# A change to a kernel

A Trainium2 kernel in raw Bass. Each change is traced through the code before it is run; then its result is given, and at the end why.

## The inputs

The reference program's inputs, by name, type and shape:

~~~text
x: float32 [4, 256, 256]
ctx_1024: float32 [4, 256, 128]
L0_xattn_in_proj_w: float32 [256, 128]
L0_xattn_conv_w: float32 [256, 1, 4]
L0_xattn_conv_b: float32 [256]
L0_xattn_x_proj_w: float32 [40, 256]
L0_xattn_dt_proj_w: float32 [256, 8]
L0_xattn_dt_proj_b: float32 [256]
L0_xattn_A_log: float32 [256, 16]
L0_xattn_D: float32 [256]
L0_ffn_router_w: float32 [64, 256]
L0_ffn_w_gate: float32 [64, 128, 256]
L0_ffn_w_up: float32 [64, 128, 256]
L0_ffn_w_down: float32 [64, 256, 128]
~~~

## The kernel

This version passes the check below. Parts that the changes do not touch are left out, as marked.

~~~python
from contextlib import ExitStack
import numpy as np
import concourse.bass as bass
from concourse import mybir
F32 = mybir.dt.float32
BF16 = mybir.dt.bfloat16
U32 = mybir.dt.uint32
U16 = mybir.dt.uint16
ALU = mybir.AluOpType
ACT = mybir.ActivationFunctionType
AX_X = mybir.AxisListType.X
P = 128
NB, L, DM, DI = 4, 256, 128, 256
H = 256
NS, KC, R = 16, 4, 8
E, TOPK, I = 64, 8, 128
C2 = DI // P
T = NB * L
NT = T // P
HN = NS // 2
STEPS = NB * C2 * 2
# ... lines 22 to 29 stand in the diff
SLOTS = E * CAP
OVER = SLOTS + E * T
KEY = 1 << 17
SPARE = T
WROW = 2 * C2 * I + H
# ... lines 35 to 37 left out
def consts():
    one = 0x3F80
    sel = np.zeros((96, 2 * NS, P), np.uint16)
# ... lines 41 to 44 left out
    tri = np.triu(ones, 1)
# ... lines 46 to 48 left out
    return {
        "c_sel": sel.reshape(96, -1),
        "c_tri": np.concatenate([tri, ones], 1),
        "c_ident": np.eye(P, dtype=np.float32),
        "c_place": np.ascontiguousarray(np.stack([over, base], 1).reshape(P, -1)),
    }
def program(nc, d, out):
    with ExitStack() as ctx:
        def sb(name, shape, dt=F32):
            return ctx.enter_context(nc.sbuf_tensor(name, shape, dt))
        def sem(name):
            return ctx.enter_context(nc.semaphore(name))
# ... lines 61 to 66 stand in the diff
        tri = sb("tri", [P, 2, P], BF16)
        ident = sb("ident", [P, P])
        place = sb("place", [P, 2, C2 * E])
        ctx_pad = sb("ctx_pad", [P, NB, L + KC - 1])
        in_proj = sb("in_proj", [P, C2, DM])
        vecs = sb("vecs", [P, C2, KC + 3 + NS])
        xp_w = sb("xp_w", [P, C2, 104])
        dt_w = sb("dt_w", [104, DI])
        rt_w = sb("rt_w", [P, C2, E])
        scaled = sb("scaled", [P, C2, KC, DM])
        conv_w = sb("conv_w", [P, C2, KC, P])
        a_exp = sb("a_exp", [P, C2, NS])
        a_neg = sb("a_neg", [P, C2, NS])
        x_sb = sb("x_sb", [P, NT, H])
        x2 = sb("x2", [P, NT, H])
        rows = sb("rows", [P, NT, ROW])
        hT = sb("hT", [P, C2, L])
        fill = sb("fill", [HALF, 2, ROW])
        u = sb("u", [P, NB, C2, L])
        bc = sb("bc", [96, NB, L], BF16)
        bc_rest = sb("bc_rest", [96, L])
        dt_low = sb("dt_low", [104, NB, L])
        dt_pos = sb("dt_pos", [P, C2, L])
        dt_abs = sb("dt_abs", [P, C2, L])
        dt_e = sb("dt_e", [P, C2, L])
        dt_ln = sb("dt_ln", [P, C2, L])
        dt_t = sb("dt_t", [P, C2, L])
        dt = sb("dt", [P, 2, C2, L])
        du = sb("du", [P, 2, C2, L])
# ... lines 96 to 100 left out
        mv = sb("mv", [P, NT, 2])
        var = sb("var", [P, NT, 1])
        rstd = sb("rstd", [P, NT, 1])
        newton = sb("newton", [P, NT, 1])
        nmr = sb("nmr", [P, NT, 1])
# ... lines 106 to 108 left out
        mv2 = sb("mv2", [P, C2, 2])
        rstd2 = sb("rstd2", [P, C2, 1])
        nmr2 = sb("nmr2", [P, C2, 1])
        var2 = sb("var2", [P, C2, 1])
        newton2 = sb("newton2", [P, C2, 1])
# ... lines 114 to 136 left out
        TH = T // 2
        hT_all = c_sb[:].rearrange("p a n l -> p (a n l)")[:, 0:C2 * T].rearrange("p (c t) -> p c t", c=C2)
        sg_all = c_sb[:].rearrange("p a n l -> p (a n l)")[:, C2 * T:C2 * T + T].rearrange("p (q t) -> p q t", q=2)
        mid_all = c_sb[:].rearrange("p a n l -> p (a n l)")[:, C2 * T + T:C2 * T + 2 * T].rearrange(
            "p (q t) -> p q t", q=2)
        w_tok = sb("w_tok", [P, 2, NT])
        back = [dA[:, q].rearrange("p n l -> p (n l)").rearrange("p (s t h) -> p s t h", s=2, h=H)
                for q in range(2)]
        s_ctx, s_small, s_const, s_x = (sem(n) for n in ("s_ctx", "s_small", "s_const", "s_x"))
        fill_made, fill_done = sem("fill_made"), sem("fill_done")
        id_made = sem("id_made")
        edges = sem("edges")
        dve_seq = sem("dve_seq")
        scaled_ready, taps_ready, conv_w_ready = sem("scaled_ready"), sem("taps_ready"), sem("conv_w_ready")
        act_seq, a_ready, s_ident = sem("act_seq"), sem("a_ready"), sem("s_ident")
        xc_ready, u_ready = sem("xc_ready"), sem("u_ready")
        xdbl_ready, low_ready, bc_ready, dtv_ready = (
            sem(n) for n in ("xdbl_ready", "low_ready", "bc_ready", "dtv_ready"))
        act_soft, soft_used, soft_ready, pool_seq, dt_ready = (
            sem(n) for n in ("act_soft", "soft_used", "soft_ready", "pool_seq", "dt_ready"))
        dA_ready, scan_done = sem("dA_ready"), sem("scan_done")
        b_ready, b_used, c_ready, c_copied = sem("b_ready"), sem("b_used"), sem("c_ready"), sem("c_copied")
        hc_pool, hc_dve, y_added = sem("hc_pool"), sem("hc_dve"), sem("y_added")
        z_stats, gz_ready = sem("z_stats"), sem("gz_ready")
# ... lines 161 to 168 stand in the diff
        weights_ready = sem("weights_ready")
        sent = sem("sent")
        count_ready, flag_ready = sem("count_ready"), sem("flag_ready")
        w_loaded = [sem(f"w_loaded{i}") for i in range(RING)]
        xs_loaded = [sem(f"xs_loaded{i}") for i in range(RING)]
        added = [sem(f"added{i}") for i in range(RING)]
        xT_psum, xT_ready, gu_ready, sg_ready, mid_ready, y_ready, y_scaled, ws_ready = (
            sem(n) for n in ("xT_psum", "xT_ready", "gu_ready", "sg_ready", "mid_ready", "y_ready", "y_scaled", "ws_ready"))
        s_back, total_ready, s_out = [sem(f"s_back{i}") for i in range(2)], sem("total_ready"), sem("s_out")
        dn_w = [sem(f"dn_w{i}") for i in range(2)]
        dn_tp, dn_t, dn_wt, dn_g, dn_s, dn_m, dn_y, dn_acc = (
            sem(n) for n in ("dn_tp", "dn_t", "dn_wt", "dn_g", "dn_s", "dn_m", "dn_y", "dn_acc"))
        CB, DTB, DD, AL = KC, KC + 1, KC + 2, KC + 3
# ... lines 182 to 184 left out
        x_rows = d["x"].rearrange("b l h -> (b l) h").rearrange("(t p) h -> p t h", p=P)
# ... lines 186 to 188 left out
        @block.sync
        def _(sp):
            for name, tile in (("in_proj", in_proj), ("vecs", vecs)):
                sp.dma_start(tile[:], d[name]).then_inc(s_small, 16)
            sp.dma_start(ctx_pad[:], d["ctxT"]).then_inc(s_ctx, 16)
            sp.dma_start(ident[:], d["c_ident"]).then_inc(s_ident, 16)
            sp.dma_start(x_sb[:], x_rows).then_inc(s_x, 16)
            sp.dma_start(xp_w[:], d["xp_w"]).then_inc(s_const, 16)
            sp.dma_start(dt_w[96:104, :], d["dt_wT"]).then_inc(s_const, 16)
            sp.dma_start(sel[:].bitcast(U16), d["c_sel"].rearrange("k (j m) -> k j m", m=P)).then_inc(s_const, 16)
            sp.dma_start(rt_w[:], d["rt_w"]).then_inc(s_const, 16)
            sp.dma_start(tri[:].bitcast(U16), d["c_tri"].rearrange("p (a m) -> p a m", a=2)).then_inc(s_const, 16)
            sp.dma_start(place[:], d["c_place"].rearrange("p (a m) -> p a m", a=2)).then_inc(s_const, 16)
            sp.wait_ge(fill_made, 2)
            for q in range(4):
                n = E // 4
                src = fill[:].rearrange("p j f -> p (j f)").unsqueeze(1).to_broadcast([HALF, n, 2 * ROW])
                sp.dma_start(slot_view[q * n:(q + 1) * n].rearrange("e p j f -> p e (j f)"),
                             src).then_inc(fill_done, 16)
            for s in range(2):
                sp.dma_start(sums[s].rearrange("(r p) h -> p r h", p=64),
                             fill[0:64, 0, 0:H].unsqueeze(1).to_broadcast([64, (T + CAP) // 64, H]),
                             ).then_inc(fill_done, 16)
            for i in range(RING):
                sp.dma_start(w_ring[:, i, :], expert_w[i]).then_inc(w_loaded[i], 16)
            sp.wait_ge(flag_ready, 1)
# ... lines 215 to 231 left out
            with sp.Else():
# ... lines 233 to 246 left out
                for i in range(RING):
                    sp.wait_ge(added[i], 32 * (E // RING))
                for q in range(2):
                    for s in range(2):
                        src = sums[s][q * (T // 2):(q + 1) * (T // 2), :].rearrange("(t p) h -> p t h", p=P)
                        sp.dma_start(back[q][:, s], src).then_inc(s_back[q], 16)
                for q in range(2):
                    sp.wait_ge(total_ready, q + 1)
                    sp.dma_start(out_rows[:, q * (NT // 2):(q + 1) * (NT // 2), :],
                                 x2[:, q * (NT // 2):(q + 1) * (NT // 2), :]).then_inc(s_out, 16)
                sp.wait_ge(s_out, 32)
        @block.tensor
# ... lines 259 to 277 stand in the diff
                mm.then_inc(xdbl_ready, 1)
            def prep_dt(b):
# ... lines 280 to 334 stand in the diff
                                          yg[:, c, lc * P:(lc + 1) * P], ident[:])
                mm.then_inc(yT_ready, 1)
            def turn_h(b):
                pe.wait_ge(h_ready, b + 1)
                for lc in range(C2):
                    for c in range(C2):
                        mm = pe.transpose(ps_post[:, c * L + lc * P:c * L + (lc + 1) * P],
                                          rows[:, 2 * b + lc, c * P:(c + 1) * P], ident[:])
# ... lines 343 to 348 stand in the diff
                                       hT[:, c, lc * P:(lc + 1) * P], rt_w[:, c, :],
                                       start=(c == 0), stop=(c == C2 - 1))
                mm.then_inc(logits_ready, 1)
            def ranks(b):
                pe.wait_ge(mask_ready, b + 1)
                strict, ones = tri[:, 0, :], tri[:, 1, :]
                for lc in range(C2):
                    o = ps_post[:, 256 + lc * E:256 + (lc + 1) * E]
                    pe.matmul(o, strict, mask[:, lc, :], start=True, stop=False)
                    mm = pe.matmul(o, ones, seen[:], start=False, stop=(lc == 0))
                    if lc:
                        mm = pe.matmul(o, ones, mask[:, 0, :], start=False, stop=True)
                mm.then_inc(rank_ready, 1)
            pe.wait_ge(scaled_ready, 2)
            pe.wait_ge(s_ident, 16)
            for c in range(C2):
                for k in range(KC):
                    mm = pe.transpose(ps[:, 6 + c, k * P:(k + 1) * P], scaled[:, c, k, :], ident[:])
# ... lines 367 to 403 stand in the diff
            ranks(NB - 1)
            pe.wait_ge(place_ready, NB)
            pe.matmul(ps_post[:, 0:E], tri[:, 1, :], seen[:], start=True, stop=True).then_inc(count_ready, 1)
            def turn(e, i, g):
# ... lines 408 to 410 left out
                for j in range(2):
                    for c in range(C2):
                        mm = pe.transpose(ps[:, i % 2, c * CAP + j * HALF:c * CAP + (j + 1) * HALF],
                                          xs[:, i, j, c * P:(c + 1) * P], ident[0:HALF, 0:HALF])
                mm.then_inc(xT_psum, 1)
            def gate_up(e, i, g):
# ... lines 417 to 420 left out
                for m in range(2):
                    for c in range(C2):
                        w = w_ring[:, i, (m * C2 + c) * I:(m * C2 + c + 1) * I]
                        mm = pe.matmul(ps[:, 2 + i % 2, m * 256:m * 256 + CAP], w, xT[:, i % 2, c, :],
                                       start=(c == 0), stop=(c == C2 - 1))
                mm.then_inc(gu_ready, 1)
            def down(e, i, g):
# ... lines 428 to 430 left out
                for j in range(2):
                    mm = pe.matmul(ps[0:HALF, 4 + i % 2, j * H:(j + 1) * H],
# ... lines 433 to 437 left out
            with pe.If(overflow):
# ... lines 439 to 445 left out
                def dense_expert(e, i, g):
                    pe.wait_ge(dn_w[i], 16 * (g + 1))
                    for q in range(2):
                        if not (isinstance(e, int) and e == 0):
                            pe.wait_ge(dn_m, 2 * e + q - 1)
                        for m in range(2):
                            for c in range(C2):
                                w = w_ring[:, i, (m * C2 + c) * I:(m * C2 + c + 1) * I]
                                mm = pe.matmul(ps[:, 2 * q + m, :], w, hT_all[:, c, q * TH:(q + 1) * TH],
                                               start=(c == 0), stop=(c == C2 - 1))
                        mm.then_inc(dn_g, 1)
                    for q in range(2):
# ... lines 458 to 460 left out
                        for t in range(NT // 2):
                            mm = pe.matmul(ps[:, 4 + 2 * q + t // 2, t % 2 * H:(t % 2 + 1) * H],
# ... lines 463 to 487 left out
        def _(act):
            def copy_c(b, n0, n1):
                for g in range(n0, n1):
                    if g == 0 and b >= 2:
                        act.wait_ge(hc_pool, SPB * (b - 1))
# ... lines 493 to 502 stand in the diff
            def silu_z(b):
                if b == 0:
                    act.wait_ge(z_stats, 1)
                for c in range(C2):
                    t = 2 * b + c
                    last = act.activation(gz[:, b, c, :], x_sb[:, t, :], ACT.Silu, bias=nmr[:, t, :],
                                          scale=rstd[:, t, :])
                last.then_inc(gz_ready, 1)
            def prep_low(b):
                act.wait_ge(xdbl_ready, b + 1)
                act.activation(dt_low[96:96 + R, b, :], ps[96:96 + R, XDBL_BANK[b], 0:L],
                               ACT.Copy).then_inc(low_ready, 1)
            def prep_soft(b):
                act.wait_ge(dtv_ready, b + 1)
                if b >= 1:
                    act.wait_ge(dt_ready, 2 * b)
                src = ps[:, 0, :] if b == 0 else ps_prep
                for c in range(C2):
                    last = act.activation(dt_abs[:, c, :], src[:, c * L:(c + 1) * L], ACT.Abs,
                                          bias=vecs[:, c, DTB:DTB + 1])
                last.then_inc(act_soft, 1)
                for c in range(C2):
                    last = act.activation(dt_pos[:, c, :], src[:, c * L:(c + 1) * L], ACT.Relu,
                                          bias=vecs[:, c, DTB:DTB + 1])
                last.then_inc(soft_used, 1)
                act.wait_ge(act_soft, 2 * b + 1)
# ... lines 529 to 535 stand in the diff
                    act.wait_ge(edges, 1)
# ... lines 537 to 610 stand in the diff
                if not (isinstance(e, int) and e < 2):
                    act.wait_ge(mid_ready, e - 1)
                act.activation(sg[:, i % 2, :], ps[:, 2 + i % 2, 0:CAP], ACT.Silu).then_inc(sg_ready, 1)
            def scale_y(e, i, g):
# ... lines 615 to 618 left out
                for j in range(2):
                    last = act.activation(y_sb[:, i, j, :], ps[0:HALF, 4 + i % 2, j * H:(j + 1) * H],
# ... lines 621 to 645 left out
        @block.gpsimd
        def _(pool):
            pool.iota(fill[:, :, ROW - 1].bitcast(U32), [[1, 2]], base=SPARE, channel_multiplier=2).then_inc(fill_made, 1)
# ... lines 649 to 659 stand in the diff
                pool.wait_ge(dt_ready, 2 * b + 1)
                pool.tensor_tensor(du[:, b % 2], dt[:, b % 2], u[:, b], ALU.mult).then_inc(dt_ready, 1)
            def times_c(s):
                b, c, h = step_of(s)
                pool.wait_ge(scan_done, s + 1)
                pool.wait_ge(c_copied, b * HN + (h + 1) * HN // 2)
                n = pool_states(s)
                a = hs[:, s % 2, HN - n:HN, :]
                pool.tensor_tensor(a, a, c_sb[:, b % 2, (h + 1) * HN - n:(h + 1) * HN, :],
                                   ALU.mult).then_inc(hc_pool, 1)
            def send(b, lo, hi):
                if lo == 0:
                    pool.wait_ge(place_ready, b + 1)
                    pool.wait_ge(weights_ready, b + 1)
                    if b == 0:
                        pool.wait_ge(fill_done, 16 * 6)
                        pool.wait_ge(id_made, 2)
                for k in range(lo, hi):
                    t = 2 * b + k // TOPK
                    pool.indirect_dma_start(
# ... lines 680 to 697 stand in the diff
            def add_rows(e, i, g):
                pool.wait_ge(y_scaled, e + 1)
                if i >= 2:
                    pool.wait_ge(added[i - 2], 32 * (g + 1))
                elif not (isinstance(g, int) and g == 0):
# ... lines 703 to 705 left out
                pool.tensor_tensor(tick[:, 1:2], tick[:, 0:1], tick[:, 0:1], ALU.add).then_inc(ticked, 1)
# ... lines 707 to 720 left out
        def _(dve):
            seq = [0]
            def link(ins):
                ins.then_inc(dve_seq, 1)
                seq[0] += 1
                dve.wait_ge(dve_seq, seq[0])
            def one_plus(b):
# ... lines 728 to 734 stand in the diff
                src = ps[0:96, XDBL_BANK[b], 0:L]
                link(dve.tensor_copy(s, src))
                link(dve.tensor_tensor(bc_rest[:], src, s, ALU.subtract))
                dve.tensor_copy(s[32:64], bc_rest[32:64])
                link(dve.tensor_copy(s[64:96], bc_rest[64:96]))
                dve.tensor_tensor(s[64:96], bc_rest[64:96], s[64:96], ALU.subtract).then_inc(bc_ready, 1)
            def stats(src, st, mv, var):
                for c in range(src.shape[1]):
                    ins = dve.bn_stats(st[:, c, :], src[:, c, :])
                link(ins)
                for c in range(src.shape[1]):
                    ins = dve.bn_aggr(mv[:, c, :], st[:, c, :])
                link(ins)
                return dve.tensor_scalar(var[:], mv[:, :, 1:2], LN_EPS, None, ALU.add)
            def scales(mv, var, rstd, newton, nmr):
                link(dve.tensor_tensor(newton[:], rstd[:], rstd[:], ALU.mult))
                link(dve.tensor_tensor(newton[:], newton[:], var[:], ALU.mult))
# ... lines 752 to 758 stand in the diff
                    dve.wait_ge(b_ready, 2 * s + q + 1)
                    ins = dve.tensor_tensor(
# ... lines 761 to 766 stand in the diff
                    dve.wait_ge(y_added, s - 1)
                dve.tensor_tensor_scan(
                    hs[:, s % 2].rearrange("p n l -> p (n l)"), dA[:, s % 2].rearrange("p n l -> p (n l)"),
                    dBu[:].rearrange("p n l -> p (n l)"), 0.0, ALU.mult, ALU.add).then_inc(scan_done, 1)
            def times_c(s):
                b, c, h = step_of(s)
                dve.wait_ge(scan_done, s + 1)
                dve.wait_ge(c_copied, b * HN + (h + 1) * HN // 2)
                n = pool_states(s)
                a = hs[:, s % 2, 0:HN - n, :]
                dve.tensor_tensor(a, a, c_sb[:, b % 2, h * HN:(h + 1) * HN - n, :],
                                  ALU.mult).then_inc(hc_dve, 1)
            def gated(b):
                dve.wait_ge(y_added, SPB * (b + 1))
                for c in range(C2):
                    ins = dve.scalar_tensor_tensor(yg[:, c, :], u[:, b, c, :], vecs[:, c, DD:DD + 1],
                                                   ps_y[:, c * L:(c + 1) * L], ALU.mult, ALU.add)
                link(ins)
                dve.wait_ge(gz_ready, b + 1)
                dve.tensor_tensor(yg[:], yg[:], gz[:, b], ALU.mult).then_inc(yg_ready, 1)
            def residual(b):
                dve.wait_ge(yT_ready, b + 1)
# ... lines 789 to 800 stand in the diff
                    dve.wait_ge(ex_ready, b)
                dve.tensor_reduce(neg_max[:], ps_post[:, 0:C2 * E].rearrange("p (t e) -> p t e", e=E), AX_X,
                                  ALU.max, negate=True).then_inc(max_ready, 1)
            def choose(b):
                dve.wait_ge(ex_ready, b + 1)
                for t in range(C2):
                    ins = dve.max(top[:, t, :], ex[:, t, :])
                link(ins)
                for t in range(C2):
                    ins = dve.match_replace(rest[:, t, :], top[:, t, :], ex[:, t, :], -1.0)
                link(ins)
                if b >= 1:
                    dve.wait_ge(rank_ready, b)
                dve.tensor_scalar(mask[:], rest[:], 0.0, None, ALU.is_lt).then_inc(mask_ready, 1)
                link(dve.reciprocal(inv_sum[:], ex_sum[:]))
                dve.wait_ge(mask_ready, b + 1)
                for t in range(C2):
                    ins = dve.scalar_tensor_tensor(rows[:, 2 * b + t, H:H + E], ex[:, t, :], inv_sum[:, t:t + 1],
                                                   mask[:, t, :], ALU.mult, ALU.mult)
                ins.then_inc(weights_ready, 1)
            def places(b):
# ... lines 822 to 834 left out
                dve.tensor_scalar(slot_of[:, 2 * b:2 * b + 2, :], key_top[:], -1.0, float(KEY), ALU.mult,
                                  ALU.add).then_inc(place_ready, 1)
            dve.memset(fill[:, :, 0:ROW - 1], 0.0).then_inc(fill_made, 1)
            dve.memset(dA[:, :, :, 0:1], 0.0).then_inc(edges, 1)
            link(dve.memset(seen[:], 0.0))
            dve.wait_ge(s_small, 32)
            for c in range(C2):
                for k in range(KC):
                    ins = dve.tensor_scalar(scaled[:, c, k, :], in_proj[:, c, :], vecs[:, c, k:k + 1], None,
                                            ALU.mult)
# ... lines 845 to 878 stand in the diff
            dve.wait_ge(count_ready, 1)
            link(dve.tensor_reduce(count[:], ps_post[:, 0:E], AX_X, ALU.max))
            dve.tensor_scalar(flag[:], count[:], float(CAP), None, ALU.is_gt).then_inc(flag_ready, 1)
            def copy_rows(e, i, g):
# ... lines 883 to 885 left out
                dve.tensor_copy(xT[:, i % 2], ps[:, i % 2, 0:C2 * CAP].rearrange("p (c s) -> p c s", c=C2)
# ... lines 887 to 899 left out
            with dve.If(overflow):
# ... lines 901 to 904 left out
                def dense_sums(e, i):
# ... lines 906 to 916 left out
                    for q in range(2):
# ... lines 918 to 920 left out
                        for t in range(NT // 2):
                            tile = x2[:, q * NT // 2 + t, :]
                            k = q * NT // 2 + t
                            ins = dve.scalar_tensor_tensor(
# ... lines 925 to 954 left out
    bc = xp[:, R:]
# ... lines 956 to 983 left out
~~~

## The check

Each version is built for the chip and then run in the instruction-level simulator with its race detector on. The run must end, and the outputs must be finite and agree with the reference within bounds. A version can fail by a data race, a semaphore race, a deadlock, NaN or inf, wrong values, a read of memory that it has not written, or a refusal by the build. The simulator fills memory that was never written with NaN and refuses most reads of bytes that still belong to an earlier tile.

## Change 1, to the kernel above

~~~diff
--- before.py
+++ after.py
@@ -22,8 +22,8 @@
 SPB = C2 * 2
 LN_EPS = 1e-5
 C_GROUPS = (0, 1, 3, 6, NS // 2)
-CONV_BANK = (4, 5, 2, 3)
-XDBL_BANK = (6, 7, 5, 6)
+CONV_BANK = (4, 7, 6, 5)
+XDBL_BANK = (6, 7, 6, 5)
 CAP = 192
 HALF = CAP // 2
 ROW = H + E + 1
@@ -61,6 +61,8 @@
         ps = ctx.enter_context(nc.psum_tensor("ps", [P, 8, 512], F32))
         ps_b = [ps[:, 2 * q:2 * q + 2, :].rearrange("p a f -> p (a f)") for q in range(2)]
         ps_c, ps_y, ps_prep, ps_post = (ps[:, k, :] for k in (4, 5, 6, 7))
+        def c_bank(b, g):
+            return ps_prep if b >= 1 and g % 2 else ps_c
         slots = nc.dram_tensor("slots", (OVER, ROW), F32, kind="Internal").ap()
         sums = [nc.dram_tensor(f"sums{q}", (T + CAP, H), F32, kind="Internal").ap() for q in range(2)]
         sel = sb("sel", [96, 2 * NS, P], BF16)
@@ -161,8 +163,8 @@
         e1_ready = sem("e1_ready")
         z_var, z_root, x2_var, x2_root = (
             sem(n) for n in ("z_var", "z_root", "x2_var", "x2_root"))
-        yg_ready, yT_ready, x2_stats, h_ready, hT_psum, hT_ready, logits_ready = (
-            sem(n) for n in ("yg_ready", "yT_ready", "x2_stats", "h_ready", "hT_psum", "hT_ready", "logits_ready"))
+        yg_ready, yT_ready, h_ready, hT_psum, hT_ready, logits_ready = (
+            sem(n) for n in ("yg_ready", "yT_ready", "h_ready", "hT_psum", "hT_ready", "logits_ready"))
         max_ready, ex_ready, mask_ready, rank_ready, rank_used, place_ready = (
             sem(n) for n in ("max_ready", "ex_ready", "mask_ready", "rank_ready", "rank_used", "place_ready"))
         ticked = sem("ticked")
@@ -259,19 +261,18 @@
         def _(pe):
             def bank_of(b):
                 return ps[:, CONV_BANK[b], :]
-            def prep_x(b):
-                for c in range(C2):
-                    for k in range(KC):
-                        mm = pe.matmul(bank_of(b)[:, c * L:(c + 1) * L], conv_w[:, c, k, :],
-                                       ctx_pad[:, b, k:k + L], start=(k == 0), stop=(k == KC - 1))
+            def prep_x(b, c):
+                if b == 2 and c == 0:
+                    pe.wait_ge(bc_ready, 1)
+                    pe.wait_ge(low_ready, 1)
+                for k in range(KC):
+                    mm = pe.matmul(bank_of(b)[:, c * L:(c + 1) * L], conv_w[:, c, k, :],
+                                   ctx_pad[:, b, k:k + L], start=(k == 0), stop=(k == KC - 1))
                 mm.then_inc(xc_ready, 1)
             def prep_bc(b):
                 pe.wait_ge(u_ready, b + 1)
                 if b == 0:
-                    pe.wait_ge(s_const, 16 * 6)
-                if b == 3:
-                    pe.wait_ge(bc_ready, 1)
-                    pe.wait_ge(low_ready, 1)
+                    pe.wait_ge(s_const, 16 * 2)
                 o = ps[0:104, XDBL_BANK[b], 0:L]
                 for c in range(C2):
                     mm = pe.matmul(o, xp_w[:, c, :], u[:, b, c, :], start=(c == 0), stop=(c == C2 - 1))
@@ -280,55 +281,61 @@
                 if b == 0:
                     pe.wait_ge(low_ready, 1)
                 elif b == 1:
-                    pe.wait_ge(low_ready, NB)
-                    pe.wait_ge(bc_ready, NB)
+                    pe.wait_ge(low_ready, 3)
+                    pe.wait_ge(bc_ready, 3)
+                else:
+                    pe.wait_ge(c_copied, b * HN)
                 o = ps[:, 0, :] if b == 0 else ps_prep
                 for c in range(C2):
                     mm = pe.matmul(o[:, c * L:(c + 1) * L], dt_w[96:96 + R, c * P:(c + 1) * P],
                                    dt_low[96:96 + R, b, :], start=True, stop=True)
                 mm.then_inc(dtv_ready, 1)
-            def spread_b(s):
+            def spread_b(s, q):
                 b, c, h = step_of(s)
                 pe.wait_ge(bc_ready, b + 1)
-                for q in range(2):
-                    if s >= 1:
-                        pe.wait_ge(b_used, 2 * (s - 1) + q + 1)
-                    elif q == 0:
-                        pe.wait_ge(soft_used, 1)
-                    else:
-                        pe.wait_ge(u_ready, NB)
-                    for k in range(4):
-                        mm = pe.matmul(ps_b[q][:, k * L:(k + 1) * L], sel[:, h * HN + 4 * q + k, :],
-                                       bc[:, b, :], start=True, stop=True)
-                    mm.then_inc(b_ready, 1)
+                if s >= 1:
+                    pe.wait_ge(b_used, 2 * (s - 1) + q + 1)
+                elif q == 0:
+                    pe.wait_ge(soft_used, 1)
+                for k in range(4):
+                    mm = pe.matmul(ps_b[q][:, k * L:(k + 1) * L], sel[:, h * HN + 4 * q + k, :],
+                                   bc[:, b, :], start=True, stop=True)
+                mm.then_inc(b_ready, 1)
             def spread_c(b, n0, n1):
                 for g in range(n0, n1):
-                    if b * HN + g >= 1:
-                        pe.wait_ge(c_copied, b * HN + g)
+                    pe.wait_ge(bc_ready, b + 1)
+                    if b == 0 and g >= 1:
+                        pe.wait_ge(c_copied, g)
+                    elif b >= 1:
+                        pe.wait_ge(c_copied, b * HN + max(g - 1, 0))
+                        if g == 1:
+                            pe.wait_ge(soft_used, b + 1)
                     for k in range(2):
-                        mm = pe.matmul(ps_c[:, k * L:(k + 1) * L], sel[:, NS + 2 * g + k, :],
+                        mm = pe.matmul(c_bank(b, g)[:, k * L:(k + 1) * L], sel[:, NS + 2 * g + k, :],
                                        bc[:, b, :], start=True, stop=True)
                     mm.then_inc(c_ready, 1)
-            def add_states(s):
+            def add_states(s, half):
                 b, c, h = step_of(s)
-                if s == 0:
-                    pe.wait_ge(bc_ready, 3)
-                    pe.wait_ge(low_ready, 3)
-                if c == 0 and h == 0 and b >= 1:
-                    pe.wait_ge(yg_ready, b)
-                pe.wait_ge(hc_pool, s + 1)
-                pe.wait_ge(hc_dve, s + 1)
-                for n in range(HN):
+                if half == 0:
+                    if s == 0:
+                        pe.wait_ge(bc_ready, 4)
+                        pe.wait_ge(low_ready, 4)
+                    if c == 0 and h == 0 and b >= 1:
+                        pe.wait_ge(yg_ready, b)
+                    pe.wait_ge(hc_pool, s + 1)
+                    pe.wait_ge(hc_dve, s + 1)
+                for n in range(half * HN // 2, (half + 1) * HN // 2):
                     mm = pe.matmul(ps_y[:, c * L:(c + 1) * L], ident[:], hs[:, s % 2, n, :],
                                    start=(h == 0 and n == 0), stop=(h == 1 and n == HN - 1))
-                mm.then_inc(y_added, 1)
+                if half == 1:
+                    mm.then_inc(y_added, 1)
             def turn_y(b):
                 pe.wait_ge(yg_ready, b + 1)
                 if b >= 1:
                     pe.wait_ge(rank_used, b)
                 else:
-                    pe.wait_ge(low_ready, NB)
-                    pe.wait_ge(bc_ready, NB)
+                    pe.wait_ge(low_ready, 2)
+                    pe.wait_ge(bc_ready, 2)
                 for c in range(C2):
                     for lc in range(C2):
                         mm = pe.transpose(ps_post[:, lc * H + c * P:lc * H + (c + 1) * P],
@@ -343,6 +350,8 @@
                 mm.then_inc(hT_psum, 1)
             def router(b):
                 pe.wait_ge(hT_ready, b + 1)
+                if b == 0:
+                    pe.wait_ge(s_const, 16 * 6)
                 for lc in range(C2):
                     for c in range(C2):
                         mm = pe.matmul(ps_post[:, lc * E:(lc + 1) * E],
@@ -367,37 +376,45 @@
                 mm.then_inc(taps_ready, 1)
             pe.wait_ge(conv_w_ready, 2)
             pe.wait_ge(s_ctx, 16)
-            prep_x(0)
-            prep_x(1)
+            for c in range(C2):
+                prep_x(0, c)
             prep_bc(0)
-            prep_x(2)
-            prep_x(3)
             prep_dt(0)
+            spread_b(0, 0)
+            spread_b(0, 1)
+            pe.wait_ge(u_ready, 1)
+            for b in range(1, NB):
+                for c in range(C2):
+                    spread_c(0, 2 * b + c - 2, 2 * b + c - 1)
+                    prep_x(b, c)
+            spread_c(0, 6, 8)
             for b in range(1, NB):
                 prep_bc(b)
-            spread_b(0)
-            pe.wait_ge(u_ready, 1)
-            spread_c(0, 0, HN)
             for s in range(STEPS):
                 b, c, h = step_of(s)
                 k = s % SPB
+                if b >= 1 and k == 1:
+                    turn_y(b - 1)
+                if b >= 1 and k == 2:
+                    turn_h(b - 1)
+                if s >= 1:
+                    add_states(s - 1, 0)
                 if s + 1 < STEPS:
-                    spread_b(s + 1)
+                    spread_b(s + 1, 0)
+                if s >= 1:
+                    add_states(s - 1, 1)
+                if s + 1 < STEPS:
+                    spread_b(s + 1, 1)
                 if k == 0 and b + 1 < NB:
                     prep_dt(b + 1)
+                if b >= 1 and k == 2:
+                    router(b - 1)
+                if b >= 1 and k == 3:
+                    ranks(b - 1)
                 if b + 1 < NB:
-                    spread_c(b + 1, C_GROUPS[k], C_GROUPS[k] + 1 if k else 0)
-                if b >= 1 and k == 1:
-                    turn_h(b - 1)
-                if b >= 1 and k == 2:
-                    ranks(b - 1)
-                add_states(s)
-                if b >= 1 and k == 0:
-                    turn_y(b - 1)
-                if b >= 1 and k == 1:
-                    router(b - 1)
-                if b + 1 < NB:
-                    spread_c(b + 1, C_GROUPS[k] + 1 if k else 0, C_GROUPS[k + 1])
+                    spread_c(b + 1, C_GROUPS[k], C_GROUPS[k + 1])
+            for half in range(2):
+                add_states(STEPS - 1, half)
             turn_y(NB - 1)
             turn_h(NB - 1)
             router(NB - 1)
@@ -493,10 +510,10 @@
                         act.wait_ge(hc_dve, SPB * (b - 1))
                     act.wait_ge(c_ready, b * HN + g + 1)
                     act.activation(c_sb[:, b % 2, 2 * g:2 * g + 2, :].rearrange("p n l -> p (n l)"),
-                                   ps_c, ACT.Copy).then_inc(c_copied, 1)
+                                   c_bank(b, g), ACT.Copy).then_inc(c_copied, 1)
             def silu_u(b):
-                act.wait_ge(xc_ready, b + 1)
                 for c in range(C2):
+                    act.wait_ge(xc_ready, C2 * b + c + 1)
                     last = act.activation(u[:, b, c, :], ps[:, CONV_BANK[b], c * L:(c + 1) * L], ACT.Silu,
                                           bias=vecs[:, c, CB:CB + 1])
                 last.then_inc(u_ready, 1)
@@ -529,7 +546,7 @@
                 act.activation(dt_e[:], dt_abs[:], ACT.Exp, scale=-1.0).then_inc(act_soft, 1)
                 act.wait_ge(act_soft, 2 * b + 2)
                 act.activation(dt_ln[:], dt_e[:], ACT.Ln, bias=1.0).then_inc(soft_ready, 1)
-            def decay(s):
+            def decay(s, n0=0, n1=HN):
                 b, c, h = step_of(s)
                 act.wait_ge(dt_ready, 2 * b + 1)
                 if s == 0:
@@ -537,74 +554,65 @@
                     act.wait_ge(a_ready, 1)
                 if s >= 2:
                     act.wait_ge(scan_done, s - 1)
-                for n in range(HN):
+                for n in range(n0, n1):
                     last = act.activation(dA[:, s % 2, n, 1:L], dt[:, b % 2, c, 1:L], ACT.Exp,
                                           scale=a_neg[:, c, h * HN + n:h * HN + n + 1])
-                last.then_inc(dA_ready, 1)
+                if n1 == HN:
+                    last.then_inc(dA_ready, 1)
             def root(var, rstd, ready, done, b):
                 act.wait_ge(ready, b + 1)
                 act.activation(rstd[:], var[:], ACT.Ln).then_inc(done, 1)
                 act.wait_ge(done, 2 * b + 1)
                 act.activation(rstd[:], rstd[:], ACT.Exp, scale=-0.5).then_inc(done, 1)
-            def norm_h(b):
-                act.wait_ge(x2_stats, b + 1)
-                for lc in range(C2):
-                    last = act.activation(rows[:, 2 * b + lc, 0:H], x2[:, 2 * b + lc, :], ACT.Identity,
-                                          bias=nmr2[:, lc, :], scale=rstd2[:, lc, :])
-                last.then_inc(h_ready, 1)
-                act.wait_ge(hT_psum, b + 1)
-                act.activation(hT[:], ps_post.rearrange("p (c l) -> p c l", c=C2),
-                               ACT.Copy).then_inc(hT_ready, 1)
             def exp_router(b):
                 act.wait_ge(max_ready, b + 1)
                 for lc in range(C2):
                     last = act.activation(ex[:, lc, :], ps_post[:, lc * E:(lc + 1) * E], ACT.Exp,
                                           bias=neg_max[:, lc:lc + 1], accum_out=ex_sum[:, lc:lc + 1])
                 last.then_inc(ex_ready, 1)
+            act.preload_act_table_set("silu_and_others")
+            for c in range(C2):
+                act.wait_ge(taps_ready, c + 1)
+                act.activation(conv_w[:, c].rearrange("p k m -> p (k m)"), ps[:, 6 + c, :],
+                               ACT.Copy).then_inc(conv_w_ready, 1)
+            silu_u(0)
+            prep_low(0)
             act.preload_act_table_set("natural_log_exp_and_others")
             act.wait_ge(s_small, 32)
             act.activation(a_exp[:], vecs[:, :, AL:AL + NS], ACT.Exp).then_inc(act_seq, 1)
             act.wait_ge(act_seq, 1)
             act.activation(a_neg[:], a_exp[:], ACT.Copy, scale=-1.0).then_inc(a_ready, 1)
-            for c in range(C2):
-                act.wait_ge(taps_ready, c + 1)
-                act.activation(conv_w[:, c].rearrange("p k m -> p (k m)"), ps[:, 6 + c, :],
-                               ACT.Copy).then_inc(conv_w_ready, 1)
+            prep_soft(0)
+            copy_c(0, 0, 1)
+            decay(0)
+            copy_c(0, 1, 4)
             root(var, rstd, z_var, z_root, 0)
+            decay(1, 0, HN // 2)
+            copy_c(0, 4, 6)
+            decay(1, HN // 2, HN)
+            copy_c(0, 6, 8)
             act.preload_act_table_set("silu_and_others")
-            silu_u(0)
-            prep_low(0)
             for b in range(1, NB):
                 silu_u(b)
+            for b in range(1, NB):
+                prep_low(b)
             for b in range(NB):
                 silu_z(b)
             act.preload_act_table_set("natural_log_exp_and_others")
-            prep_soft(0)
-            for b in range(1, NB):
-                prep_low(b)
-            copy_c(0, 0, 2)
-            decay(0)
-            copy_c(0, 2, HN)
             for s in range(STEPS):
                 b, c, h = step_of(s)
                 k = s % SPB
-                if s + 1 < STEPS and k < 3:
+                if b >= 1 and k == 3:
+                    exp_router(b - 1)
+                if 1 <= s < STEPS - 1:
                     decay(s + 1)
-                if b + 1 < NB:
-                    copy_c(b + 1, C_GROUPS[k], C_GROUPS[k] + 1 if k else 0)
+                if b >= 1 and k == 1:
+                    root(var2, rstd2, x2_var, x2_root, b - 1)
                 if k == 0 and b + 1 < NB:
                     prep_soft(b + 1)
-                if b >= 1 and k == 0:
-                    root(var2, rstd2, x2_var, x2_root, b - 1)
-                if b >= 1 and k == 1:
-                    norm_h(b - 1)
-                    exp_router(b - 1)
                 if b + 1 < NB:
-                    copy_c(b + 1, C_GROUPS[k] + 1 if k else 0, C_GROUPS[k + 1])
-                if s + 1 < STEPS and k == 3:
-                    decay(s + 1)
+                    copy_c(b + 1, C_GROUPS[k], C_GROUPS[k + 1])
             root(var2, rstd2, x2_var, x2_root, NB - 1)
-            norm_h(NB - 1)
             exp_router(NB - 1)
             def silu_gate(e, i, g):
                 act.wait_ge(gu_ready, e + 1)
@@ -649,11 +657,11 @@
             pool.iota(rows[:, :, ROW - 1].bitcast(U32), [[P, NT]], base=0, channel_multiplier=1).then_inc(id_made, 1)
             def soft(b):
                 pool.wait_ge(soft_ready, b + 1)
-                pool.wait_ge(e1_ready, b + 1)
+                pool.wait_ge(e1_ready, b)
                 pool.tensor_tensor(dt_t[:], dt_e[:], dt_t[:], ALU.subtract).then_inc(pool_seq, 1)
-                pool.wait_ge(pool_seq, 2 * b + 1)
+                pool.wait_ge(pool_seq, 2 * b - 1)
                 pool.tensor_tensor(dt_t[:], dt_ln[:], dt_t[:], ALU.add).then_inc(pool_seq, 1)
-                pool.wait_ge(pool_seq, 2 * b + 2)
+                pool.wait_ge(pool_seq, 2 * b)
                 if b >= 2:
                     pool.wait_ge(scan_done, SPB * (b - 1))
                 pool.tensor_tensor(dt[:, b % 2], dt_pos[:], dt_t[:], ALU.add).then_inc(dt_ready, 1)
@@ -680,18 +688,15 @@
                         slots, bass.IndirectOffsetOnAxis(slot_of[:, t, k % TOPK:k % TOPK + 1], 0),
                         rows[:, t, :], None).then_inc(sent, 16)
             pool.memset(tick[:], 0.0).then_inc(id_made, 1)
-            soft(0)
             for s in range(STEPS):
                 b, c, h = step_of(s)
                 k = s % SPB
                 times_c(s)
                 if k == 0 and b + 1 < NB:
                     soft(b + 1)
-                if k == 3 and b >= 1:
-                    send(b - 1, 0, 4)
-                if k < 3 and b >= 2:
-                    send(b - 2, 4 * k + 4, 4 * k + 8)
-            send(NB - 2, 4, 2 * TOPK)
+                if b >= 2:
+                    send(b - 2, 4 * k, 4 * k + 4)
+            send(NB - 2, 0, 2 * TOPK)
             send(NB - 1, 0, 2 * TOPK)
             pool.wait_ge(sent, 16 * NT * TOPK)
             pool.wait_ge(flag_ready, 1)
@@ -728,7 +733,15 @@
                 dve.wait_ge(act_soft, 2 * b + 2)
                 if b >= 1:
                     dve.wait_ge(dt_ready, 2 * b)
-                dve.tensor_scalar(dt_t[:], dt_e[:], 1.0, -1.0, ALU.add, ALU.add).then_inc(e1_ready, 1)
+                return dve.tensor_scalar(dt_t[:], dt_e[:], 1.0, -1.0, ALU.add, ALU.add)
+            def first_soft():
+                link(one_plus(0))
+                link(dve.tensor_tensor(dt_t[:], dt_e[:], dt_t[:], ALU.subtract))
+                dve.wait_ge(soft_ready, 1)
+                link(dve.tensor_tensor(dt_t[:], dt_ln[:], dt_t[:], ALU.add))
+                dve.tensor_tensor(dt[:, 0], dt_pos[:], dt_t[:], ALU.add).then_inc(dt_ready, 1)
+                dve.wait_ge(dt_ready, 1)
+                dve.tensor_tensor(du[:, 0], dt[:, 0], u[:, 0], ALU.mult).then_inc(dt_ready, 1)
             def prep_parts(b):
                 dve.wait_ge(xdbl_ready, b + 1)
                 s = bc[:, b, :]
@@ -752,7 +765,7 @@
                 link(dve.tensor_scalar(newton[:], newton[:], -0.5, 1.5, ALU.mult, ALU.add))
                 link(dve.tensor_tensor(rstd[:], rstd[:], newton[:], ALU.mult))
                 return dve.scalar_tensor_tensor(nmr[:], mv[:, :, 0:1], -1.0, rstd[:], ALU.mult, ALU.mult)
-            def scan_step(s):
+            def step_inputs(s):
                 b, c, h = step_of(s)
                 dve.wait_ge(dt_ready, 2 * b + 2)
                 for q in range(2):
@@ -761,6 +774,7 @@
                         dBu[:, 4 * q:4 * q + 4, :], ps_b[q].rearrange("p (n l) -> p n l", n=4),
                         du[:, b % 2, c, :].unsqueeze(1).to_broadcast([P, 4, L]), ALU.mult)
                     ins.then_inc(b_used, 1)
+            def scan_step(s):
                 dve.wait_ge(b_used, 2 * s + 2)
                 dve.wait_ge(dA_ready, s + 1)
                 if s >= 2:
@@ -789,12 +803,17 @@
                 tiles = x2[:, 2 * b:2 * b + 2, :]
                 link(dve.tensor_tensor(tiles, ps_post.rearrange("p (t h) -> p t h", h=H),
                                        x_sb[:, 2 * b:2 * b + 2, :], ALU.add))
-                if b >= 1:
-                    dve.wait_ge(h_ready, b)
                 stats(tiles, st2, mv2, var2).then_inc(x2_var, 1)
-            def residual_scales(b):
+            def norm_h(b):
                 dve.wait_ge(x2_root, 2 * b + 2)
-                scales(mv2, var2, rstd2, newton2, nmr2).then_inc(x2_stats, 1)
+                link(scales(mv2, var2, rstd2, newton2, nmr2))
+                for lc in range(C2):
+                    last = dve.tensor_scalar(rows[:, 2 * b + lc, 0:H], x2[:, 2 * b + lc, :], rstd2[:, lc, :],
+                                             nmr2[:, lc, :], ALU.mult, ALU.add)
+                last.then_inc(h_ready, 1)
+            def copy_hT(b):
+                dve.wait_ge(hT_psum, b + 1)
+                dve.tensor_copy(hT[:], ps_post.rearrange("p (c l) -> p c l", c=C2)).then_inc(hT_ready, 1)
             def router_max(b):
                 dve.wait_ge(logits_ready, b + 1)
                 if b >= 1:
@@ -845,34 +864,40 @@
                 ins.then_inc(scaled_ready, 1)
             dve.wait_ge(s_x, 16)
             stats(x_sb[:], st, mv, var).then_inc(z_var, 1)
-            dve.wait_ge(z_root, 2)
-            scales(mv, var, rstd, newton, nmr).then_inc(z_stats, 1)
             prep_parts(0)
-            one_plus(0)
-            for b in range(1, NB):
-                prep_parts(b)
+            first_soft()
             for s in range(STEPS):
                 b, c, h = step_of(s)
                 k = s % SPB
+                step_inputs(s)
+                if b >= 1 and k == 1:
+                    residual(b - 1)
+                if b >= 1 and k == 2:
+                    copy_hT(b - 1)
+                if b >= 1 and k == 3:
+                    choose(b - 1)
+                if k == 1 and b + 1 < NB:
+                    one_plus(b + 1).then_inc(e1_ready, 1)
+                if s == 0:
+                    dve.wait_ge(z_root, 2)
+                    scales(mv, var, rstd, newton, nmr).then_inc(z_stats, 1)
                 scan_step(s)
+                times_c(s)
+                if s == 0:
+                    for later in range(1, NB):
+                        prep_parts(later)
                 if b >= 1 and k == 0:
                     gated(b - 1)
                 if b >= 1 and k == 1:
-                    residual_scales(b - 1)
+                    norm_h(b - 1)
                 if b >= 1 and k == 2:
-                    choose(b - 1)
-                times_c(s)
-                if k == 0 and b + 1 < NB:
-                    one_plus(b + 1)
-                if b >= 1 and k == 0:
-                    residual(b - 1)
-                if b >= 1 and k == 1:
                     router_max(b - 1)
-                if b >= 1 and k == 2:
+                if b >= 1 and k == 3:
                     places(b - 1)
             gated(NB - 1)
             residual(NB - 1)
-            residual_scales(NB - 1)
+            norm_h(NB - 1)
+            copy_hT(NB - 1)
             router_max(NB - 1)
             choose(NB - 1)
             places(NB - 1)
~~~

### Trace

1. The diff, in order.
 - `CONV_BANK` becomes (4,7,6,5) and `XDBL_BANK` (6,7,6,5). `c_bank` alternates ps_c (bank 4) and ps_prep (bank 6) for b>=1. `x2_stats` goes.
 - PE: `prep_x` is split per c; waits change in `prep_bc`, `prep_dt`, `spread_b`, `spread_c`, `add_states`, `turn_y`, `router`; the loop is reordered.
 - ACT: `silu_u` counts per c, `decay` splits, `norm_h` leaves, tables are reordered.
 - Pool: soft(0) goes; counts of `e1_ready` and `pool_seq` shift; sends are regrouped.
 - DVE: `first_soft`, `step_inputs`, `norm_h`, `copy_hT`, new loop order.

2. Prologue banks. Taps fill banks 6 and 7; ACT copies them, `conv_w_ready` 2. prep_x(0) writes bank 4, xc_ready 1, 2. silu_u(0) waits 1, then 2, and gives u_ready 1. prep_bc(0) waits u_ready 1 and writes bank 6, whose taps were read before `conv_w_ready` 2. Its constant is xp_w, and its wait also stands for prep_dt(0)'s dt_w, plus whatever the count 32 means: six DMAs share `s_const`.

3. Does `s_const` >= 32 prove that xp_w and dt_w landed? The skill's DMA page says two DMAs in flight on one semaphore can fill the count for each other, and completion is not FIFO per issuing engine. The issue order is xp_w, dt_w, sel, rt_w, tri, place, with no wait between them. An increment from sel can therefore meet the wait at 32 while dt_w has not landed. prep_bc(0) then reads `xp_w[:, c, :]`, and prep_dt(0) reads `dt_w[96:96+R]`. The former wait was 16*6 = 96, the total, which only all six together can reach. The new wait is a partial count that different increments can meet. Nothing printed orders the queue between the six.

4. Does another wait cover this? Before prep_bc(0), PE has passed `scaled_ready`, `s_ident` 16, `conv_w_ready`, `s_ctx` 16 and `u_ready`. None carries an s_const increment. `s_small` covers only in_proj and vecs: two DMAs, waited at 32 = their total. The other shared counts seen, such as `fill_done` 16*6, are totals. So the partial wait stands open. sel is next read by spread_b(0,0), still before the 96 wait in router(0); that read has no wait of its own beyond 32.

5. How does sel reach PE? spread_b(0,0) waits `bc_ready` 1 and `soft_used` 1. bc_ready follows from xdbl on DVE, soft_used from ACT; neither waits on s_const. The `sp` stream's waits do not feed these either. sel is the third DMA, so even under in-order completion 32 says nothing about it. `c_sel` is 96 partitions by 32*128 2-byte values, 786432 bytes; by the skill's fit this is roughly 4 µs. The spread_b(0) read is unordered with the DMA's write on every schedule. The matmul operand `sel[:, h * HN + 4 * q + k, :]` is either racing or, if late enough, merely unproved.

6. Remaining places, PE banks. prep_dt(0) waits low_ready 1 and writes bank 0. spread_b(0,0) writes banks 0 and 1 after soft_used 1; spread_b(0,1) writes banks 2 and 3, used by no convolution now. spread_c(0,0,1) writes bank 4 after u_ready 1. prep_x(1) writes bank 7, taps finished. prep_x(2,0) writes bank 6 after bc_ready 1 and low_ready 1, so x_dbl 0 has been read. prep_x(3) writes bank 5. prep_bc(1) waits u_ready 2 and reuses bank 7 after silu_u(1); banks 6 and 5 follow alike. These close.

7. Is there a cycle in the prologue? PE spread_c(0) g=1 waits c_copied 1; ACT copies g=0 after prep_soft(0), which needs dtv_ready 1, issued earlier. ACT decay(0) waits dt_ready 1, given by DVE first_soft, which needs act_soft 2 and soft_ready 1. root waits z_var, early. c_copied reaches 8 before silu_u(1); PE issues groups 0 to 5 beside the convolutions without waiting on u_ready 2. decay(1) precedes the second silu table and has no scan wait. No cycle appears here.

8. First loop trips. DVE s=0: step_inputs uses b_ready 1 and 2, the scan uses dA_ready 1, times_c(0), then prep_parts(1..3) on xdbl_ready 2..4. PE s=0 runs spread_b(1,0) after b_used 1, then prep_dt(1) after low_ready 3 and bc_ready 3, so x_dbl 2 in bank 6 is drained. add_states(0) waits bc_ready 4 before touching bank 5. turn_y(0) needs counts of 2 for bank 7; x_dbl 1 is drained. ACT prep_soft(1) waits dtv_ready 2, issued before add_states(0). These close.

9. Alternating c banks at b=1: prep_dt(1) uses bank 6; group g=1 waits soft_used 2, so it is drained. Group g waits c_copied 8+g-1, which is group g-2, the same bank. prep_dt(2) waits c_copied 16, all of batch 1's copies. ACT's Abs reads precede its Relu on the same queue, and soft_used comes after.

10. Soft counters: Pool soft(1) waits e1_ready 1, pool_seq 1, then 2; soft(3) waits 5 and 6. These match three calls. DVE `one_plus(1)` at s=1 waits act_soft 4 and dt_ready 2. du from first_soft brings dt_ready to 2, and step_inputs(0) waits 2 on DVE.

11. Router chain: norm_h(0) waits x2_root 2, which ACT issues after decay(2); decay(2) waits scan_done 1. hT, logits, max and exp follow at k=2 and 3, choose(0) at s=7 before scan_step(7). ACT exp_router(0) at s=7 waits max_ready 1, given at s=6. ranks(0) waits mask_ready 1 after spread_b(8,1), whose b_used 16 comes from step_inputs(7), before choose. No cycle. rows' write by norm_h on the same engine needs no x2_stats.

12. The partial `s_const` wait is the fault: an unsatisfied order exists from the start, by steps 3 to 5. A race detector would name it as a wait that several DMAs' increments can meet, or, once the read of sel or xp_w is checked, as a data race. The wait itself comes at prep_bc(0), ahead of every sel read, so the semaphore form is met first. The doubt is whether the detector accepts the two DMAs on one SP queue as ordered; the skill denies that order, and sel's gap would remain as a data race.

Verdict before the run: it fails with a semaphore race (chance of passing: 8 in 100).

### Result

The version failed with a data race.

~~~text
PsumBankConflict: PSUM bank conflict (core 0): Activation READ(ps) and the earlier PE WRITE(ps) both use PSUM bank 4, partitions 0-31, and nothing orders them: the earlier instruction is PE instruction #16 and engine Activation is only synchronized with PE instructions through #12.
Prior Instruction I-318 :  PE Matmult out=[dt.float32@ps_set+2304:[[4096, 128], [1, 256]]] in=[dt.float32@ctx_pad_set+3:[[1036, 128], [1, 256]], dt.float32@conv_w_set+896:[[1024, 128], [1, 128]]] start_tensor_calc=False stop_tensor_calc=True tile_size=(128, 128) tile_position=(0, 0)  update:S[xc_ready]++1
Current Instruction I-1415 : ACT Activation wait:S[xc_ready]>=1 out=[dt.float32@u_set:[[2048, 128], [1, 256]]] in=[dt.float32@ps_set+2048:[[4096, 128], [1, 256]], dt.float32@vecs_set+4:[[46, 128], [1, 1]], 1, 0] func=ActivationFunctionType.Silu 
~~~

## Trying a fix

Activation I-1415 is `silu_u(0)`, c=0: it reads ps from 2048, bank 4 columns 0-255, after `xc_ready`>=1. PE I-318 writes ps from 2304, the other half of bank 4; ctx_pad+3 and conv_w+896 make it c=1, k=3. Eight tap transposes precede the convolution, so c=0 is PE #9 to #12 and c=1 is #13 to #16. The wait covers only #12. The new per-c wait caused this, because bank safety ignores columns. Batches 1 to 3 repeat it. A repair can hold ACT until both halves are written, keeping the split `prep_x` and its interleaving. Separately, trace steps 3 to 5 stand: `s_const` 32 proves neither xp_w and dt_w nor sel, so that one wait needs the total, 96.

~~~diff
--- before.py
+++ after.py
@@ -273,5 +273,5 @@
                 pe.wait_ge(u_ready, b + 1)
                 if b == 0:
-                    pe.wait_ge(s_const, 16 * 2)
+                    pe.wait_ge(s_const, 16 * 6)
                 o = ps[0:104, XDBL_BANK[b], 0:L]
                 for c in range(C2):
@@ -513,6 +513,6 @@
                                    c_bank(b, g), ACT.Copy).then_inc(c_copied, 1)
             def silu_u(b):
+                act.wait_ge(xc_ready, C2 * (b + 1))
                 for c in range(C2):
-                    act.wait_ge(xc_ready, C2 * b + c + 1)
                     last = act.activation(u[:, b, c, :], ps[:, CONV_BANK[b], c * L:(c + 1) * L], ACT.Silu,
                                           bias=vecs[:, c, CB:CB + 1])
~~~

`silu_u(b)` now starts after 2, 4, 6 or 8 counts, when the last matmul into its bank is complete, and PE reuses each bank only behind `u_ready` or a later drain. No cycle appears: PE reaches both halves of batch 1 with `c_copied` 1, which ACT gives earlier. The 96 total also covers sel, with all six DMAs issued before any SP wait. The risk is another fault in the reordered loop or in left-out lines. Chance of passing: 80 in 100.

The patched version passed the check.

The run confirms the pair of edits, though not on a chip; no run tested the `s_const` hunk alone. The patch cures the bank conflict and gives up `silu_u(0)`'s overlap with `prep_x(0, 1)`. The 96 wait orders more than needed: `prep_bc(0)` also waits for rt_w, tri and place. "Batches 1 to 3 repeat it" is false: ACT first copies group 7 of batch 0, which PE issues after `prep_x(3, 1)`.

## Why change 1 failed

The rule that decides the case, from the message and the Trainium skill's PSUM page, is that two engines may not use one bank and quadrant at once, even at disjoint columns. The first kernel was protected because `prep_x` incremented `xc_ready` once, after both halves, and `silu_u` waited for that count before its first read.

On a chip an overlap raises `PSUM_COLLISION` and colliding readers mostly get wrong data, by that page, so it is not only a checker objection.

The trace in hindsight. Step 2 wrote "silu_u(0) waits 1, then 2, and gives u_ready 1" and passed on, as if disjoint columns sufficed. Step 6 checked reuse of banks between uses, never the two halves sharing one.

Step 12 took the partial `s_const` wait for the first fault met, and that is false, though the wait does come before every `sel` read: `prep_bc(0)` first waits `u_ready` 1, which follows both Silu reads, so the bank conflict precedes the `s_const` wait.

Steps 3 to 5 still describe a real gap: a wait at 32 on a semaphore that six DMAs raise, with no other wait covering `sel` before its first read. The DMA page supports it. The checker never ran the 32 wait with the bank conflict gone, so whether it would report this gap, and as which failure, is open. The patched version closes the gap with the total, 96.

Step 11 named the wrong decay: `root` for batch 0's x2 runs at s = 5, after decay(6), which waits `scan_done` 5, not decay(2) and 1. Its finding of no cycle there still holds.

To carry over. When a change lets a reader start after part of a PSUM bank is produced, check whether another engine is still writing the rest of that bank and quadrant, since disjoint columns do not separate them.
